# A change to a kernel

A Trainium2 kernel in Tile. Each change is traced through the code before it is run; then its result is given, and at the end why.

## The inputs

From the reference program:

~~~python
kernel_name = 'mk_recurrent_d1_jaxref_r4_987214'
_drawn_inputs = setup_inputs
def setup_inputs(seed: int=0):
    np.random.seed(seed)
    _w = jnp.asarray
    def _L0_attn_setup():
        import jax, jax.numpy as jnp
        import numpy as np
        import math
        FACTOR = 1
        key = jax.random.key(seed)
        x = jax.random.normal(key, (8, 128, 1024), dtype=jnp.float32)
        return {'x': x}
    _L0_attn_in = _L0_attn_setup()
    def _L0_ffn_setup():
        import jax, jax.numpy as jnp
        import numpy as np
        LORA_SCALING = 1.0 / 2.0
        def _qlora_linear(x, wq, A, B):
            w = jnp.tile(wq, (1, 4))
            base = x @ w.T
            lora = x @ A.T @ B.T
            return base + lora * LORA_SCALING
        key = jax.random.key(seed)
        ks = jax.random.split(key, 10)
        d, h, r = (1024, 2752, 2)
        return {'x': jax.random.normal(ks[0], (16, 1, d), dtype=jnp.float32), 'w1q': jax.random.normal(ks[1], (h, d // 4), dtype=jnp.float32) * 0.02, 'a1': jax.random.normal(ks[2], (r, d), dtype=jnp.float32) * 0.02, 'b1': jax.random.normal(ks[3], (h, r), dtype=jnp.float32) * 0.02, 'w3q': jax.random.normal(ks[4], (h, d // 4), dtype=jnp.float32) * 0.02, 'a3': jax.random.normal(ks[5], (r, d), dtype=jnp.float32) * 0.02, 'b3': jax.random.normal(ks[6], (h, r), dtype=jnp.float32) * 0.02, 'w2q': jax.random.normal(ks[7], (d, h // 4), dtype=jnp.float32) * 0.02, 'a2': jax.random.normal(ks[8], (r, h), dtype=jnp.float32) * 0.02, 'b2': jax.random.normal(ks[9], (d, r), dtype=jnp.float32) * 0.02}
    _L0_ffn_in = _L0_ffn_setup()
    _d = {'L0_attn_x': _L0_attn_in['x'], 'L0_ffn_w1q': _L0_ffn_in['w1q'], 'L0_ffn_a1': _L0_ffn_in['a1'], 'L0_ffn_b1': _L0_ffn_in['b1'], 'L0_ffn_w3q': _L0_ffn_in['w3q'], 'L0_ffn_a3': _L0_ffn_in['a3'], 'L0_ffn_b3': _L0_ffn_in['b3'], 'L0_ffn_w2q': _L0_ffn_in['w2q'], 'L0_ffn_a2': _L0_ffn_in['a2'], 'L0_ffn_b2': _L0_ffn_in['b2']}
    _x0 = _d['L0_attn_x']
    _d['L0_attn_x'] = jax.random.normal(jax.random.fold_in(jax.random.key(seed), 1), (2, 2048, 1024), dtype=_x0.dtype)
    del _x0
    return _d
def setup_inputs(seed=0):
    import zlib
    import numpy as np
    out = dict(_drawn_inputs(seed))
    spreads = {}
    factors = {'L0_ffn_a1': 8.0,
     'L0_ffn_b1': 8.0,
     'L0_ffn_a3': 8.0,
     'L0_ffn_b3': 8.0,
     'L0_ffn_a2': 8.0,
     'L0_ffn_b2': 8.0}
    for name, (base, spread) in spreads.items():
        noise = np.random.default_rng([zlib.crc32(name.encode()), seed]).standard_normal(out[name].shape)
        drawn = base * np.exp(spread * noise) if base else spread * noise
        out[name] = jnp.asarray(drawn.astype(out[name].dtype))
    for name, factor in factors.items():
        out[name] = (out[name] * factor).astype(out[name].dtype)
    return out
~~~

## The kernel

This version passes the check below.

~~~python
from contextlib import ExitStack
import concourse.bass as bass
import concourse.tile as tile
from concourse import mybir
from concourse._compat import with_exitstack
from concourse.masks import make_identity
F32 = mybir.dt.float32
U32 = mybir.dt.uint32
I32 = mybir.dt.int32
AF = mybir.ActivationFunctionType
ALU = mybir.AluOpType
L = 1024
H = 2752
Q1 = L // 4
Q2 = H // 4
TOP = 6
EPS = 1e-5
P = 128
RT = 4
NR = RT * P
NC = 6
NL = 129
FULL = 5
REST = Q2 - FULL * P
QF = FULL * P
MID = 2 * FULL
STEPS = MID + 1 + RT
ROLLS = 5
LEAD = 4
@with_exitstack
def block_kernel(ctx: ExitStack, tc: tile.TileContext, x, w13t, w0t, w5t, w2t, a13, b13, b5, a2t, tf, ti, pick, out):
    nc = tc.nc
    rows = x.shape[0]
    macros = rows // NR
    def pool(name, bufs, space=None):
        kw = {} if space is None else {"space": space}
        return ctx.enter_context(tc.tile_pool(name=name, bufs=bufs, **kw))
    const = pool("const", 1)
    p1 = pool("p1", 1)
    p2 = pool("p2", 2)
    p3 = pool("p3", 3)
    p5 = pool("p5", ROLLS)
    small = pool("small", 3)
    keep = pool("keep", 9)
    dram = pool("dram", 9, bass.MemoryType.DRAM)
    ps = pool("ps", 2, bass.MemoryType.PSUM)
    psf = pool("psf", 5, bass.MemoryType.PSUM)
    psu = pool("psu", 1, bass.MemoryType.PSUM)
    def bank(name):
        return ps.tile([P, 512], F32, tag="ps", name=name)
    def full(name):
        return psf.tile([P, 512], F32, tag="psf", name=name)
    ident = const.tile([P, P], F32)
    base = const.tile([P, 1], I32)
    basef = const.tile([P, 1], F32)
    mhalf = const.tile([P, 1], F32)
    tf_sb = const.tile([P, 8, P], F32)
    ti_sb = const.tile([P, 6, NL], F32)
    w13_sb = const.tile([P, FULL, 8, 2, P], F32)
    w5_sb = const.tile([P, 2, 4, P], F32)
    w2_sb = const.tile([P, NC, L], F32)
    b5_sb = const.tile([P, P], F32)
    b13_sb = const.tile([P, FULL, 8], F32)
    a2_sb = const.tile([P, 4 * NC, 2], F32)
    a13_sb = const.tile([P, 8, 32], F32)
    pick_sb = const.tile([P, P], F32)
    minus = const.tile([P, 1], F32)
    b = const.tile([P, 513], F32, name="b")
    def constants():
        nc.gpsimd.memset(mhalf, -0.5)
        nc.gpsimd.memset(minus, -1.0)
        nc.gpsimd.memset(minus[0:1, :], 0.0)
        nc.gpsimd.memset(b[:, 512:513], 0.0)
        make_identity(nc, ident)
        nc.gpsimd.iota(base, pattern=[[0, 1]], base=0, channel_multiplier=2 * L)
    def fold_b(b, bcs):
        at = lambda first, par, n: bass.AP(b.tensor, b.offset + first, [list(b.ap[0]), [par, 2], [n, P]])
        nc.gpsimd.tensor_tensor(bcs[:, 0:2, :], at(0, 1, 2), at(512, -1, -2), ALU.subtract)
        nc.gpsimd.tensor_tensor(bcs[:, 2:4, :], at(2, -1, 2), at(510, 1, -2), ALU.add)
    def lessen(w, w0):
        nc.vector.scalar_tensor_tensor(w(0), w0, minus, w(0), ALU.mult, ALU.add)
        nc.gpsimd.tensor_tensor(w(1), w(1), w0, ALU.subtract)
    def fold_a(a, yc, rest):
        half = lambda lo: a[:, lo : lo + 256].rearrange("p (n o) -> p o n", o=2)
        nc.vector.scalar_tensor_tensor(yc[:, 0:2, :], half(0), rest, half(256), ALU.subtract, ALU.add)
        nc.vector.tensor_tensor(yc[:, 2:4, :], half(0), half(256), ALU.subtract)
    def fold_lora(nat):
        pairs = p1.tile([P, 2, 8, 4], F32, tag="e2", name="a_pairs")
        nc.gpsimd.tensor_tensor(pairs, nat[:, 0], nat[:, 1], ALU.add)
        nc.gpsimd.memset(a13_sb, 0.0)
        whole = p1.tile([P, 8, 4], F32, tag="o2", name="a_whole")
        nc.gpsimd.tensor_tensor(whole[:, :2], pairs[:, 0, :2], pairs[:, 1, :2], ALU.add)
        nc.gpsimd.tensor_tensor(whole[:, 2:], pairs[:, 0, 2:], pairs[:, 1, 2:], ALU.subtract)
        nc.scalar.activation(a13_sb[:, :, :4], whole, AF.Copy, scale=0.125)
    class Corr:
        def __init__(self, m):
            self.m, self.x, self.scratch, self.parts, self.lag, self.w = m, {}, {}, {}, {}, None
        def load(self, r, pool=None, tag="x"):
            row = (self.m * RT + r) * P
            self.x[r] = (pool or p3).tile([P, L], F32, tag=tag, name=f"x_{self.m}_{r}")
            nc.sync.dma_start(self.x[r], x[row : row + P, :])
        def stats(self, r):
            n, xt = f"{self.m}_{r}", self.x[r]
            stats = small.tile([P, 2, 6], F32, tag="stats", name=f"stats_{n}")
            for h in range(2):
                nc.vector.bn_stats(stats[:, h, :], xt[:, h * 512 : (h + 1) * 512])
            mv = small.tile([P, 2], F32, tag="mv", name=f"mv_{n}")
            nc.vector.bn_aggr(mv, stats)
            var = small.tile([P, 1], F32, tag="var", name=f"var_{n}")
            nc.vector.tensor_scalar(var, mv[:, 1:2], EPS, None, ALU.add)
            rstd = small.tile([P, 1], F32, tag="rstd", name=f"rstd_{n}")
            nc.gpsimd.tensor_tensor(rstd, var, mhalf, ALU.pow)
            shift = small.tile([P, 1], F32, tag="shift", name=f"shift_{n}")
            nc.gpsimd.tensor_scalar(shift, mv[:, 0:1], rstd, -1.0, ALU.mult, ALU.mult)
            self.parts[r] = (shift, rstd)
        def norm(self, r, tags=("yc", "bcs")):
            n, xt = f"{self.m}_{r}", self.x[r]
            shift, rstd = self.parts[r]
            rest = small.tile([P, 1], F32, tag="rest", name=f"rest_{n}")
            nc.scalar.activation(xt, xt, AF.Identity, bias=shift, scale=rstd, accum_out=rest)
            nc.gpsimd.tensor_scalar(rest, rest, 1.0 / Q1, None, ALU.mult)
            a = p1.tile([P, 512], F32, tag="a", name=f"a_{n}")
            yc = p1.tile([P, 4, P], F32, tag=tags[0], name=f"yc_{n}")
            bcs = p1.tile([P, 4, P], F32, tag=tags[1], name=f"bcs_{n}")
            nc.vector.tensor_tensor(a, xt[:, :512], xt[:, 512:], ALU.add)
            fold_a(a, yc, rest)
            nc.gpsimd.tensor_tensor(b[:, :512], xt[:, :512], xt[:, 512:], ALU.subtract)
            fold_b(b[:, :], bcs)
            self.parts[r] = (yc, bcs)
        def save(self, r):
            scr = dram.tile([P, 2 * L], F32, tag="scr", name=f"scr_{self.m}_{r}")
            xt = self.x.pop(r)
            nc.sync.dma_start(scr[:, :L], xt)
            nc.sync.dma_start(scr[:, L:], xt)
            self.scratch[r] = scr
        def turn(self, r):
            m = self.m
            if r == 0:
                self.yT = p2.tile([P, 2, NR], F32, tag="yT", name=f"yT_{m}")
                self.cT = p1.tile([P, 2, NR], F32, tag="cT", name=f"cT_{m}")
                self.bT = p1.tile([P, 4, NR], F32, tag="bT", name=f"bT_{m}")
            cols = slice(r * P, (r + 1) * P)
            for i, src in enumerate(self.parts.pop(r)):
                t = bank(f"t{i}_{m}_{r}")
                for k in range(4):
                    nc.tensor.transpose(t[:, k * P : (k + 1) * P], src[:, k, :], ident)
                t3 = t.rearrange("p (k n) -> p k n", k=4)
                if i == 0:
                    nc.scalar.copy(self.yT[:, :, cols], t3[:, 0:2, :])
                    nc.scalar.copy(self.cT[:, :, cols], t3[:, 2:4, :])
                else:
                    nc.scalar.copy(self.bT[:, :, cols], t3)
        def lora_sum(self):
            acc = bank(f"ua_{self.m}")
            src = [self.yT[:, k, :] for k in range(2)] + [self.cT[:, k, :] for k in range(2)]
            src += [self.bT[:, k, :] for k in range(4)]
            for half in range(2):
                for g in range(4):
                    k = 4 * half + g
                    nc.tensor.matmul(
                        acc[32 * g : 32 * g + 32, :], lhsT=a13_sb[:, k, :], rhs=src[k], start=(half == 0), stop=(half == 1)
                    )
            self.some = p1.tile([P, NR], F32, tag="us", name=f"us_{self.m}")
            nc.scalar.copy(self.some, acc)
        def lora_spread(self):
            acc = bank(f"u_{self.m}")
            nc.tensor.matmul(acc, lhsT=pick_sb, rhs=self.some, start=True, stop=True)
            self.u = p1.tile([P, NR], F32, tag="u", name=f"u_{self.m}")
            nc.scalar.copy(self.u, acc)
        def lora_rows(self):
            rows = dram.tile([4, NR], F32, tag="rows", name=f"rows_{self.m}")
            nc.sync.dma_start(rows, self.u[0:4, :])
            self.yU = p1.tile([P, NR], F32, tag="yU", name=f"yU_{self.m}")
            nc.sync.dma_start(self.yU[1:, :], self.yT[1:, 0, :])
            nc.sync.dma_start(self.yU[0:1, :], self.u[2:3, :])
            nc.sync.dma_start(self.yT[0:1, 0, :], self.u[0:1, :])
            self.second = p1.tile([P, 2, NR], F32, tag="second", name=f"second_{self.m}")
            for i in range(2):
                nc.sync.dma_start(
                    self.second[:, i, :], bass.AP(rows.tensor, rows.offset + (2 * i + 1) * NR, [[0, P], [1, NR]])
                )
        def power(self, g, bank=bank):
            m = self.m
            src = (self.yT, self.cT, self.bT[:, 0:2, :], self.bT[:, 2:4, :])[g]
            e, o = bank(f"fe_{m}_{g}"), bank(f"fo_{m}_{g}")
            nc.tensor.matmul(e, lhsT=tf_sb[:, 2 * g, :], rhs=src[:, 0, :], start=True, stop=True)
            nc.tensor.matmul(o, lhsT=tf_sb[:, 2 * g + 1, :], rhs=src[:, 1, :], start=True, stop=True)
            if g == 0:
                self.pwy = p1.tile([P, 2, NR], F32, tag="pwy", name=f"pwy_{m}")
                to = self.pwy
            else:
                to = src
            ec = p1.tile([P, NR], F32, tag="ec", name=f"ec_{m}_{g}")
            e2 = p1.tile([P, NR], F32, tag="e2", name=f"e2_{m}_{g}")
            o2 = p1.tile([P, NR], F32, tag="o2", name=f"o2_{m}_{g}")
            nc.scalar.copy(ec, e)
            nc.scalar.activation(e2, e, AF.Square)
            nc.scalar.activation(o2, o, AF.Square)
            nc.vector.tensor_tensor(to[:, 1, :], ec, o, ALU.mult)
            nc.gpsimd.tensor_tensor(to[:, 0, :], e2, o2, ALU.add)
            if g == 3:
                nc.gpsimd.tensor_tensor(self.bT[:, 0:2, :], self.bT[:, 0:2, :], to, ALU.add)
        def lags(self, r):
            n = f"{self.m}_{r}"
            cols = slice(r * P, (r + 1) * P)
            pw = [t[:, k, cols] for t in (self.pwy, self.cT, self.bT) for k in range(2)]
            even, odd = bank(f"e_{n}"), bank(f"o_{n}")
            for acc, parts in ((odd, (2,)), (even, (0, 1))):
                for par in range(2):
                    for g in parts:
                        k = 2 * g + 1 - par
                        nc.tensor.matmul(
                            acc[:, par * NL : (par + 1) * NL], lhsT=pw[k], rhs=ti_sb[:, k, :],
                            start=(g == parts[0]), stop=(g == parts[-1]),
                        )
            oc = p1.tile([P, 2 * NL], F32, tag="oc", name=f"oc_{n}")
            nc.scalar.copy(oc, odd[:, : 2 * NL])
            corr = p1.tile([P, L], F32, tag="corr", name=f"corr_{n}")
            lag_at = lambda first, par, step, count: bass.AP(
                corr.tensor, corr.offset + first, [list(corr.ap[0]), [par, 2], [step, count]]
            )
            by_par = lambda t, count: t.rearrange("p (o n) -> p o n", o=2)[:, :, :count]
            nc.vector.tensor_tensor(
                lag_at(1, -1, 2, P), by_par(even[:, : 2 * NL], P), by_par(oc, P), ALU.add
            )
            nc.vector.tensor_tensor(
                lag_at(511, 1, -2, P), by_par(even[:, : 2 * NL], P), by_par(oc, P), ALU.subtract
            )
            nc.vector.tensor_tensor(corr[:, 256:257], even[:, 2 * NL - 1 : 2 * NL], oc[:, 2 * NL - 1 : 2 * NL], ALU.add)
            nc.scalar.copy(corr[:, 513:], bass.AP(corr.tensor, corr.offset + 511, [list(corr.ap[0]), [-1, 511]]))
            return corr
        def search(self, r, corr):
            n = f"{self.m}_{r}"
            if r == 0:
                self.top = small.tile([P, RT, 8], F32, tag="top", name=f"top_{self.m}")
            nc.vector.max(self.top[:, r, :], corr)
            where = small.tile([P, 8], U32, tag="where", name=f"where_{n}")
            nc.vector.max_index(where, self.top[:, r, :], corr)
            lag = keep.tile([P, 8], U32, tag="lag", name=f"lag_{n}")
            nc.vector.tensor_scalar(lag, where, float(L - 1), basef, ALU.min, ALU.add)
            self.lag[r] = lag
        def weights(self):
            m, top = self.m, self.top
            e = small.tile([P, RT, TOP], F32, tag="e", name=f"e6_{m}")
            total = small.tile([P, RT], F32, tag="total", name=f"total_{m}")
            first = bass.AP(top.tensor, top.offset, [list(top.ap[0]), [8, RT], [0, TOP]])
            nc.vector.tensor_tensor(e, top[:, :, :TOP], first, ALU.subtract)
            nc.scalar.activation(e, e, AF.Exp)
            nc.vector.reduce_sum(total, e, mybir.AxisListType.X)
            nc.vector.reciprocal(total, total)
            self.w = small.tile([P, RT, TOP], F32, tag="w", name=f"w_{m}")
            each = bass.AP(total.tensor, total.offset, [list(total.ap[0]), [1, RT], [0, TOP]])
            nc.vector.tensor_tensor(self.w, e, each, ALU.mult)
    class Gathers:
        def __init__(self):
            self.ready, self.flying, self.s = [], [], {}
        def add(self, st, r):
            self.ready += [(st, r, k) for k in range(TOP)]
        def begin(self):
            while self.ready and len(self.flying) < LEAD:
                st, r, k = self.ready.pop(0)
                g = p5.tile([P, L], F32, tag="roll", name=f"roll_{st.m}_{r}_{k}")
                nc.gpsimd.indirect_dma_start(
                    out=g, out_offset=None, in_=st.scratch[r].rearrange("p (n o) -> (p n) o", o=1),
                    in_offset=bass.IndirectOffsetOnAxis(ap=st.lag[r][:, k : k + 1], axis=0),
                )
                self.flying.append((st, r, k, g))
        def sum(self, count):
            for _ in range(count):
                if not self.flying:
                    self.begin()
                st, r, k, g = self.flying.pop(0)
                w = st.w[:, r, k : k + 1]
                if k == 0:
                    s = self.s[st.m, r] = p3.tile([P, L], F32, tag="s", name=f"s_{st.m}_{r}")
                    nc.scalar.activation(s, g, AF.Copy, scale=w)
                else:
                    s = self.s[st.m, r]
                    nc.vector.scalar_tensor_tensor(s, g, w, s, ALU.mult, ALU.add)
    class Ffn:
        def __init__(self, m, st):
            self.m, self.st = m, st
            self.zs, self.late, self.accs = {}, [], {}
        def start(self):
            self.zf = [p1.tile([P, NR], F32, tag=f"zf{c}", name=f"zf_{self.m}_{c}") for c in range(NC)]
            self.u2 = psu.tile([P, NR], F32, tag="u2", name=f"u2_{self.m}")
        def seed(self, i, which=(0, 1)):
            if i >= 4 * FULL:
                return
            c, j = divmod(i, 4)
            for wi in which:
                acc = full(f"gu_{self.m}_{c}_{j}_{wi}")
                q = 2 * j + wi
                nc.scalar.activation(acc, self.st.second[:, wi, :], AF.Copy, scale=b13_sb[:, c, q : q + 1])
                self.accs.setdefault(i, []).append(acc)
        def a2(self, c, zs, rows):
            for j, z in enumerate(zs):
                nc.tensor.matmul(
                    self.u2[32 * j : 32 * j + 2, :], lhsT=a2_sb[:rows, 4 * c + j, :], rhs=z[:rows, :],
                    start=(c == 0), stop=(c == FULL),
                )
        def flush(self):
            while self.late:
                self.late.pop(0)()
        def up(self, c, pair, mid, half):
            zs, zf, st = self.zs.setdefault(c, []), self.zf[c], self.st
            for jj in range(2):
                j = 2 * pair + jj
                accs = self.accs.pop(4 * c + j)
                for wi, acc in enumerate(accs):
                    for k in range(2):
                        y = (st.yT[:, 0, :], st.yU)[wi] if k == 0 else st.yT[:, 1, :]
                        nc.tensor.matmul(
                            acc, lhsT=w13_sb[:, c, 2 * j + wi, k, :], rhs=y, start=False, stop=(k == 1),
                            skip_group_check=True,
                        )
                z = p5.tile([P, NR], F32, tag="z", name=f"z_{self.m}_{c}_{j}")
                nc.scalar.activation(z, accs[0], AF.Silu)
                self.seed(4 * c + j + 2)
                nc.vector.tensor_tensor(z, z, accs[1], ALU.mult)
                zs.append(z)
                if j == 1:
                    nc.gpsimd.tensor_tensor(zf, zs[0], zs[1], ALU.add)
                elif j > 1:
                    nc.gpsimd.tensor_tensor(zf, zf, z, ALU.add)
                if jj == 0:
                    self.flush()
                    mid()
                    half()
            if pair == 1:
                self.late.append(lambda: self.a2(c, zs, P))
        def up_rest(self, mid, half):
            accs = []
            for j in range(4):
                acc = full(f"gu_{self.m}_{FULL}_{j}")
                for k in range(2):
                    nc.tensor.matmul(acc, lhsT=w5_sb[:, k, j, :], rhs=self.st.yT[:, k, :], start=(k == 0), stop=False)
                accs.append(acc)
                if j == 1:
                    self.flush()
                    mid()
                    half()
            for j, acc in enumerate(accs):
                at = slice(32 * j, 32 * j + 4)
                nc.tensor.matmul(acc, lhsT=b5_sb[at, :], rhs=self.st.u[at, :], start=False, stop=True)
            zs = self.zs[FULL] = []
            for j, acc in enumerate(accs):
                z = p5.tile([P, NR], F32, tag="z", name=f"z_{self.m}_{FULL}_{j}")
                nc.scalar.activation(z[:64, :], acc[:64, :], AF.Silu)
                nc.vector.tensor_tensor(z[:64, :], z[:64, :], acc[64:, :], ALU.mult)
                zs.append(z)
            self.late.append(lambda: self.a2(FULL, zs, 64))
            last = self.zf[FULL]
            nc.gpsimd.tensor_tensor(last[:64, :], zs[0][:64, :], zs[1][:64, :], ALU.add)
            nc.gpsimd.tensor_tensor(last[:64, :], last[:64, :], zs[2][:64, :], ALU.add)
            nc.vector.tensor_tensor(last[:64, :], last[:64, :], zs[3][:64, :], ALU.add)
        def lora_mid(self):
            self.flush()
            last = self.zf[FULL]
            for j in range(4):
                nc.vector.scalar_tensor_tensor(
                    last[0:2, :], self.u2[32 * j : 32 * j + 2, :], 0.5, last[0:2, :], ALU.mult, ALU.add
                )
            nc.scalar.copy(last[64:, :], last[:64, :])
        def down(self, r, mid, half):
            row = (self.m * RT + r) * P
            xs = []
            for d in range(2):
                xt = p2.tile([P, 512], F32, tag="x2", name=f"x2_{self.m}_{r}_{d}")
                nc.sync.dma_start(xt, x[row : row + P, d * 512 : (d + 1) * 512])
                xs.append(xt)
            accs = [full(f"y_{self.m}_{r}_{d}") for d in range(2)]
            rc = slice(r * P, (r + 1) * P)
            for d, acc in enumerate(accs):
                for c in range(FULL):
                    nc.tensor.matmul(
                        acc, lhsT=self.zf[c][:, rc], rhs=w2_sb[:, c, d * 512 : (d + 1) * 512], start=(c == 0), stop=False
                    )
                if d == 0:
                    if r == 0:
                        self.lora_mid()
                    mid()
                    half()
            for d, acc in enumerate(accs):
                at = slice(64 * d, 64 * d + 64)
                nc.tensor.matmul(
                    acc, lhsT=self.zf[FULL][at, rc], rhs=w2_sb[at, FULL, d * 512 : (d + 1) * 512], start=False, stop=True
                )
            return accs, xs
        def out(self, r, accs, xs, s):
            row = (self.m * RT + r) * P
            last = self.m == macros - 1 and r == RT - 1
            for d in range(2):
                cols = slice(d * 512, (d + 1) * 512)
                g = p2.tile([P, 512], F32, tag="g", name=f"g_{self.m}_{r}_{d}")
                nc.scalar.activation(g, accs[d], AF.Silu)
                nc.vector.tensor_tensor(g, s[:, cols], g, ALU.mult)
                (nc.vector if last else nc.gpsimd).tensor_tensor(g, g, xs[d], ALU.add)
                nc.sync.dma_start(out[row : row + P, cols], g)
    def plan(m, st, nxt, after, gathers, ffn_next):
        pre, mid, half, end = ([[] for _ in range(STEPS)] for _ in range(4))
        first = m == 0
        sums = [(1, 0)] * 7 + [(1, 2)] * 3 + [(1, 1), (0, 0), (2, 1), (2, 1), (0, 0)]
        sums[8] = (2, 2)
        sums[10] = (0, 0)
        sums[9] = (2, 2)
        if first:
            for r in range(RT):
                look(st, r, mid[1 + r], end[1 + r], gathers)
            end[RT].append(st.weights)
            sums = [(0, 0)] * 5 + [(1, 0)] * 2 + [(1, 1)] + [(2, 2)] * 2 + [(2, 1), (2, 1), (2, 1), (2, 1), (0, 0)]
            for c in range(1, FULL):
                if c > 1:
                    pre[c - 2].append(lambda c=c: load_first(c))
                end[c - 1].append(lambda c=c: lessen_part(c))
            pre[FULL - 2].append(lambda: load_first(FULL))
            end[FULL - 1].append(lambda: lessen_part(FULL))
        if nxt is not None:
            if first:
                loads, stats, norms, turns = (1, 2, 4, 5), (3, 4, 5, 6), (4, 5, 6, 7), (6, 7, 8, 9)
                tags = (("yc", "bcs"), ("e2", "o2")) * 2
            else:
                loads, stats, norms, turns = (None, None, 1, 3), (None, 1, 3, 5), (0, 2, 4, 6), (2, 4, 6, 8)
                tags = (("yc", "bcs"),) * RT
            for r in range(RT):
                if loads[r] is not None:
                    pre[loads[r]].append(lambda r=r: nxt.load(r))
                if stats[r] is not None:
                    end[stats[r]].append(lambda r=r: nxt.stats(r))
                end[norms[r]].append(lambda r=r: (nxt.norm(r, tags[r]), nxt.save(r)))
                pre[turns[r]].append(lambda r=r: nxt.turn(r))
            mid[8 + first].append(nxt.lora_sum)
            (mid[9] if first else pre[9]).append(lambda: nxt.power(0))
            (pre[10] if first else mid[9]).append(lambda: nxt.power(1))
            (mid[10] if first else pre[10]).append(lambda: nxt.power(2))
            (pre[11] if first else mid[10]).append(lambda: nxt.power(3))
            (mid[11] if first else pre[11]).extend([nxt.lora_spread, nxt.lora_rows])
            if first:
                ats, thens = (mid[12], pre[13], mid[13], mid[14]), (end[12], mid[13], end[13], end[14])
            else:
                ats, thens = mid[MID + 1 :], end[MID + 1 :]
            for r in range(RT):
                look(nxt, r, ats[r], thens[r], gathers)
            end[STEPS - 1].append(nxt.weights)
            mid[STEPS - 1].append(lambda: (ffn_next.seed(0), ffn_next.seed(1, (0,))))
            end[STEPS - 1].insert(0, lambda: ffn_next.seed(1, (1,)))
        if after is not None:
            pre[MID + 2].append(lambda: after.load(0))
            pre[MID + 4].append(lambda: after.load(1))
            end[MID + 4].append(lambda: after.stats(0))
        return pre, mid, half, end, sums
    def look(st, r, at, then, gathers):
        box = []
        at.append(lambda: box.append(st.lags(r)))
        then.append(lambda: (st.search(r, box.pop()), gathers.add(st, r)))
    first_times = {}
    def load_first(c):
        w0 = first_times[c] = p3.tile([P, 8, P], F32, tag="s", name=f"w0_{c}")
        if c < FULL:
            nc.sync.dma_start(w0, bass.AP(w0t.tensor, w0t.offset + c * 8 * P, [[0, P], [P, 8], [1, P]]))
        else:
            nc.sync.dma_start(w0[:, :4, :], bass.AP(w0t.tensor, w0t.offset + c * 8 * P, [[0, P], [P, 4], [1, P]]))
    def lessen_part(c):
        w0 = first_times.pop(c)
        if c < FULL:
            lessen(lambda k: w13_sb[:, c, :, k, :], w0)
        else:
            lessen(lambda k: w5_sb[:, k, :, :], w0[:, :4, :])
    with tc.manual_schedule():
        corrs = [Corr(m) for m in range(macros)] + [None, None]
        ffns = [Ffn(m, corrs[m]) for m in range(macros)] + [None]
        gathers = Gathers()
        st = corrs[0]
        st.load(0)
        nat = p1.tile([P, 2, 2, 8, 4], F32, tag="pwy", name="a_nat")
        nc.sync.dma_start(nat, a13)
        st.load(1)
        st.load(2)
        st.load(3, p3, "s")
        nc.sync.dma_start(pick_sb, pick)
        nc.sync.dma_start(tf_sb, tf)
        nc.sync.dma_start(w13_sb[:, 0], w13t[:, 0])
        load_first(0)
        nc.sync.dma_start(b13_sb, b13)
        nc.sync.dma_start(w13_sb[:, 1], w13t[:, 1])
        load_first(1)
        nc.sync.dma_start(ti_sb, ti)
        nc.sync.dma_start(a2_sb, a2t)
        nc.sync.dma_start(b5_sb, b5)
        constants()
        st.stats(0)
        st.stats(1)
        st.norm(0)
        st.stats(2)
        st.norm(1, ("zf0", "zf1"))
        st.turn(0)
        st.stats(3)
        fold_lora(nat)
        st.norm(2, ("zf2", "zf3"))
        st.turn(1)
        st.norm(3, ("zf4", "zf5"))
        st.turn(2)
        st.turn(3)
        nc.vector.tensor_copy(basef, base)
        lessen_part(0)
        st.lora_sum()
        st.power(0, full)
        st.lora_spread()
        st.lora_rows()
        for g in range(1, 4):
            st.power(g, full)
        for r in range(RT):
            st.save(r)
        for c in range(2, FULL):
            nc.sync.dma_start(w13_sb[:, c], w13t[:, c])
        nc.sync.dma_start(w5_sb, w5t)
        nc.sync.dma_start(w2_sb, w2t)
        ffns[0].seed(0)
        ffns[0].seed(1)
        for m in range(macros):
            ffn = ffns[m]
            ffn.start()
            pre, mid, half, end, sums = plan(m, corrs[m], corrs[m + 1], corrs[m + 2], gathers, ffns[m + 1])
            for p in range(STEPS):
                for f in pre[p]:
                    f()
                gathers.begin()
                middle = lambda p=p: [f() for f in mid[p]]
                def others(p=p):
                    gathers.sum(sums[p][0])
                    for f in half[p]:
                        f()
                if p < MID:
                    ffn.up(p // 2, p % 2, middle, others)
                elif p == MID:
                    ffn.up_rest(middle, others)
                else:
                    r = p - MID - 1
                    accs, xs = ffn.down(r, middle, others)
                    ffn.out(r, accs, xs, gathers.s.pop((m, r)))
                gathers.sum(sums[p][1])
                for f in end[p]:
                    f()
def _tables():
    import numpy as np
    def wave(f, t):
        return np.exp(-2j * np.pi * (np.outer(t, f) % L) / L)
    n, j, k = np.arange(P), np.arange(64), np.arange(65)
    blocks = []
    for par in range(2):
        w = wave(4 * k, 2 * n + par)
        real = w.real.copy()
        if par:
            real[:, 64] = w.imag[:, 64]
        blocks.append(np.concatenate([real, w.imag[:, 1:64]], 1))
    for par in range(2):
        w = wave(4 * j + 2, 2 * n + par)
        blocks.append(np.concatenate([w.real, w.imag], 1))
    odd = 2 * n + 1
    blocks += [wave(odd, 2 * n + par).real for par in range(2)]
    last = wave(odd, 2 * n + 2).imag
    last[-1] *= 0.5
    blocks += [last, wave(odd, 2 * n + 1).imag]
    weight = np.full(65, 4.0)
    weight[[0, 64]] = 2.0
    fy, wy = np.concatenate([4 * k, 4 * k[1:64]]), np.concatenate([weight, weight[1:64]])
    dy = np.where(fy == 256, 0.0, np.where(fy == 0, 4.0, 8.0))
    fc = np.tile(4 * j + 2, 2)
    back = []
    for f, even, cross in ((fy, wy, dy), (fc, 4.0, 8.0), (odd, 4.0, 8.0)):
        for lags, scale in ((2 * np.arange(NL), even), (2 * np.arange(NL) + 1, cross)):
            back.append((scale / L * wave(f, lags).real).T)
    return np.stack(blocks, 1).astype(np.float32), np.ascontiguousarray(np.stack(back, 1).astype(np.float32))
def kernel(**inputs):
    import numpy as np
    import concourse.bacc as bacc
    from concourse.bass_utils import run_bass_kernel_spmd
    f32 = np.float32
    v = {k[3:] if k == "L0_attn_x" else k[7:]: np.asarray(a) for k, a in inputs.items()}
    xin = np.ascontiguousarray(inputs["L0_attn_x"])
    w13 = np.stack([v[k].reshape(4, Q2, P, 2)[:, :QF].reshape(4, FULL, P, P, 2) for k in ("w1q", "w3q")])
    w13 = np.ascontiguousarray(w13.transpose(4, 2, 1, 0, 5, 3)).reshape(P, FULL, 8, 2, P)
    w0 = np.zeros((FULL + 1, 8, P), f32)
    w0[:FULL] = w13[0, :, :, 0]
    b = np.stack([v[k].reshape(4, Q2, 2)[:, :QF].reshape(4, FULL, P, 2) for k in ("b1", "b3")])
    b = b.transpose(4, 2, 1, 0, 3).reshape(2, FULL, 8, P)
    w13[0, :, :, 0] = b[0]
    b13 = np.ascontiguousarray(b[1].transpose(2, 0, 1))
    w5 = np.zeros((P, 2, 4, P), f32)
    for name, to in (("w1q", 2), ("w3q", 66)):
        w5[..., to : to + REST] = v[name].reshape(4, Q2, P, 2)[:, QF:].transpose(2, 3, 0, 1)
    w0[FULL, :4] = w5[0, 0]
    w5[0, 0] = 0
    w2t = np.zeros((P, NC, L), f32)
    w2t[:, :FULL] = v["w2q"].T[:QF].reshape(FULL, P, L).transpose(1, 0, 2)
    for to in (0, 64):
        w2t[to : to + 2, FULL] = v["b2"].T
        w2t[to + 2 : to + 2 + REST, FULL] = v["w2q"].T[QF:]
    a13 = np.zeros((P, 4, 8, 4), f32)
    both = np.concatenate([v["a1"], v["a3"]]).T
    n = np.arange(P)
    for par in range(2):
        k, at = 2 * n + par, (2 * n + 2, 2 * n + 1)[par]
        for part in (par, 2 + par):
            for i, t in enumerate((k, k + 256, k + 512, k + 768)):
                a13[:, 2 * (i % 2) + i // 2, part] = both[t]
        for i, t in enumerate((k, k + 512, -k, 512 - k)):
            a13[:, 2 * (i % 2) + i // 2, 4 + par] = both[t % L]
        for i, t in enumerate((at, at + 512, 512 - at, -at)):
            a13[:, 2 * (i % 2) + i // 2, 6 + par] = both[t % L]
    a13[-1, [1, 3], 6] = 0
    a13 = a13.reshape(P, 2, 2, 8, 4).transpose(0, 2, 1, 3, 4).copy()
    pick = np.zeros((P, P), f32)
    b5 = np.zeros((P, P), f32)
    a2t = np.zeros((P, 4 * NC, 2), f32)
    b1, b3 = (v[k].T.reshape(2, 4, Q2) for k in ("b1", "b3"))
    for i in range(4):
        at = 32 * i
        for g in range(4):
            pick[32 * g + np.arange(4), 32 * i + np.arange(4)] = 1.0
        b5[at : at + 2, 2 : 2 + REST] = b1[:, i, QF:]
        b5[at + 2 : at + 4, 66 : 66 + REST] = b3[:, i, QF:]
    a2 = v["a2"].T.reshape(4, Q2, 2)
    for j in range(4):
        for c in range(FULL):
            a2t[:, 4 * c + j] = a2[j, c * P : (c + 1) * P]
        a2t[2 : 2 + REST, 4 * FULL + j] = a2[j, QF:]
    tf, ti = _tables()
    arrays = {
        "x": xin.reshape(-1, L), "w13t": w13, "w0t": w0, "w5t": w5, "w2t": w2t,
        "a13": a13, "b13": b13, "b5": b5, "a2t": a2t, "tf": tf, "ti": ti, "pick": pick,
    }
    nc = bacc.Bacc("TRN2", target_bir_lowering=False, num_devices=1)
    args = [nc.dram_tensor(f"in_{k}", a.shape, F32, kind="ExternalInput").ap() for k, a in arrays.items()]
    args.append(nc.dram_tensor("out_0", arrays["x"].shape, F32, kind="ExternalOutput").ap())
    with tile.TileContext(nc) as tc:
        block_kernel(tc, *args)
    r = run_bass_kernel_spmd(nc, [{f"in_{k}": a for k, a in arrays.items()}], core_ids=[0])
    return r.results[0]["out_0"].reshape(xin.shape)
~~~

## The check

Each version is built for the chip and then run in the instruction-level simulator with its race detector on. The run must end, and the outputs must be finite and agree with the reference within bounds. A version can fail by a data race, a semaphore race, a deadlock, NaN or inf, wrong values, a read of memory that it has not written, or a refusal by the build. The simulator fills memory that was never written with NaN and refuses most reads of bytes that still belong to an earlier tile. Tile gives a tile its slot at its first write; tiles of one tag take their slots in the order in which the code first writes them, while other ready work may be reordered; a deadlock over slots is found when the kernel is built.

## Change 1, to the kernel above

~~~diff
--- before.py
+++ after.py
@@ -167,19 +167,105 @@
             nc.tensor.matmul(acc, lhsT=pick_sb, rhs=self.some, start=True, stop=True)
             self.u = p1.tile([P, NR], F32, tag="u", name=f"u_{self.m}")
             nc.scalar.copy(self.u, acc)
-        def lora_rows(self):
             rows = dram.tile([4, NR], F32, tag="rows", name=f"rows_{self.m}")
             nc.sync.dma_start(rows, self.u[0:4, :])
-            self.yU = p1.tile([P, NR], F32, tag="yU", name=f"yU_{self.m}")
-            nc.sync.dma_start(self.yU[1:, :], self.yT[1:, 0, :])
-            nc.sync.dma_start(self.yU[0:1, :], self.u[2:3, :])
-            nc.sync.dma_start(self.yT[0:1, 0, :], self.u[0:1, :])
             self.second = p1.tile([P, 2, NR], F32, tag="second", name=f"second_{self.m}")
             for i in range(2):
                 nc.sync.dma_start(
                     self.second[:, i, :], bass.AP(rows.tensor, rows.offset + (2 * i + 1) * NR, [[0, P], [1, NR]])
                 )
-        def power(self, g, bank=bank):
+            nc.scalar.copy(self.yT[0:1, 0, :], acc[0:1, :])
+            nc.scalar.copy(self.yU[0:1, :], acc[32:33, :])
+        def again(self):
+            self.yU = p1.tile([P, NR], F32, tag="yU", name=f"yU_{self.m}")
+            nc.scalar.copy(self.yU, self.yT[:, 0, :])
+        def norm_first(self, r, b, yc):
+            xt = self.x[r]
+            shift, rstd = self.parts[r]
+            rest = small.tile([P, 1], F32, tag="rest", name=f"rest_{self.m}_{r}")
+            nc.scalar.activation(xt, xt, AF.Identity, bias=shift, scale=rstd, accum_out=rest)
+            nc.gpsimd.tensor_scalar(rest, rest, 1.0 / Q1, None, ALU.mult)
+            a = p1.tile([P, 512], F32, tag="a", name=f"a_{self.m}_{r}")
+            nc.vector.tensor_tensor(b[:, :512], xt[:, :512], xt[:, 512:], ALU.subtract)
+            nc.vector.tensor_tensor(a, xt[:, :512], xt[:, 512:], ALU.add)
+            fold_a(a, yc, rest)
+            self.parts[r] = (b, yc)
+        def back_first(self, r, back):
+            b = self.parts[r][0]
+            nc.scalar.copy(back, bass.AP(b.tensor, b.offset + 512, [list(b.ap[0]), [-1, 257]]))
+            self.parts[r] += (back,)
+        def turn_first(self, r, signs):
+            m = self.m
+            if r == 0:
+                self.yT = p2.tile([P, 2, NR], F32, tag="yT", name=f"yT_{m}")
+                self.cT = p1.tile([P, 2, NR], F32, tag="cT", name=f"cT_{m}")
+                self.bT = p1.tile([P, 4, NR], F32, tag="bT", name=f"bT_{m}")
+                self.some = p1.tile([P, NR], F32, tag="us", name=f"us_{m}")
+            cols = slice(r * P, (r + 1) * P)
+            b, yc, back = self.parts.pop(r)
+            t = full(f"t1_{m}_{r}")
+            for k, (at, sign) in enumerate(((0, 1), (1, 1), (2, 0), (1, 0))):
+                for h, (src, e) in enumerate(((b, ident), (back, signs[sign]))):
+                    times = bass.AP(src.tensor, src.offset + at, [list(src.ap[0]), [2, P]])
+                    nc.tensor.matmul(t[:, k * P : (k + 1) * P], lhsT=times, rhs=e, start=(h == 0), stop=(h == 1))
+            nc.scalar.copy(self.bT[:, :, cols], t.rearrange("p (k n) -> p k n", k=4))
+            t = full(f"t0_{m}_{r}")
+            for k in range(4):
+                nc.tensor.transpose(t[:, k * P : (k + 1) * P], yc[:, k, :], ident)
+            t3 = t.rearrange("p (k n) -> p k n", k=4)
+            nc.scalar.copy(self.yT[:, :, cols], t3[:, 0:2, :])
+            nc.scalar.copy(self.cT[:, :, cols], t3[:, 2:4, :])
+        def lora_sum_first(self, r, count):
+            cols = slice(r * P, (r + count) * P)
+            acc = bank(f"ua_{self.m}_{r}")
+            src = [self.yT[:, k, cols] for k in range(2)] + [self.cT[:, k, cols] for k in range(2)]
+            src += [self.bT[:, k, cols] for k in range(4)]
+            for half in range(2):
+                for g in range(4):
+                    k = 4 * half + g
+                    nc.tensor.matmul(
+                        acc[32 * g : 32 * g + 32, : count * P], lhsT=a13_sb[:, k, :], rhs=src[k],
+                        start=(half == 0), stop=(half == 1),
+                    )
+            nc.scalar.copy(self.some[:, cols], acc[:, : count * P])
+        def lora_first(self, ffn):
+            m = self.m
+            self.yU = p1.tile([P, NR], F32, tag="yU", name=f"yU_{m}")
+            nc.gpsimd.tensor_copy(self.yU, self.yT[:, 0, :])
+            self.second = p1.tile([P, 2, NR], F32, tag="second", name=f"second_{m}")
+            self.u = p1.tile([P, NR], F32, tag="u", name=f"u_{m}")
+            self.pwy = p1.tile([P, 2, NR], F32, tag="pwy", name=f"pwy_{m}")
+            ec = p1.tile([P, NR], F32, tag="ec", name=f"ec_{m}_0")
+            e2 = p1.tile([P, NR], F32, tag="e2", name=f"e2_{m}_0")
+            o2 = p1.tile([P, NR], F32, tag="o2", name=f"o2_{m}_0")
+            def on_all(i):
+                acc = full(f"second_{m}_{i}")
+                col = pick_sb[:, 2 * i + 1 : 2 * i + 2]
+                every = bass.AP(col.tensor, col.offset, [list(col.ap[0]), [0, P]])
+                nc.tensor.matmul(acc, lhsT=every, rhs=self.some, start=True, stop=True)
+                return acc
+            e = full(f"fe_{m}_0")
+            nc.tensor.matmul(e, lhsT=tf_sb[:, 0, :], rhs=self.yT[:, 0, :], start=True, stop=True)
+            nc.scalar.copy(ec, e)
+            nc.scalar.activation(e2, e, AF.Square)
+            gate = on_all(0)
+            nc.vector.tensor_copy(self.second[:, 0, :], gate)
+            ffn.seed(0, (0,))
+            acc = full(f"u_{m}")
+            nc.tensor.matmul(acc, lhsT=pick_sb, rhs=self.some, start=True, stop=True)
+            nc.vector.tensor_copy(self.yT[0:1, 0, :], acc[0:1, :])
+            nc.vector.tensor_copy(self.yU[0:1, :], acc[32:33, :])
+            nc.vector.tensor_copy(self.u, acc)
+            o = full(f"fo_{m}_0")
+            nc.tensor.matmul(o, lhsT=tf_sb[:, 1, :], rhs=self.yT[:, 1, :], start=True, stop=True)
+            nc.vector.tensor_tensor(self.pwy[:, 1, :], ec, o, ALU.mult)
+            up = on_all(1)
+            nc.scalar.copy(self.second[:, 1, :], up)
+            ffn.seed(0, (1,))
+            nc.scalar.activation(o2, o, AF.Square)
+            nc.gpsimd.tensor_tensor(self.pwy[:, 0, :], e2, o2, ALU.add)
+            ffn.seed(1)
+        def power(self, g):
             m = self.m
             src = (self.yT, self.cT, self.bT[:, 0:2, :], self.bT[:, 2:4, :])[g]
             e, o = bank(f"fe_{m}_{g}"), bank(f"fo_{m}_{g}")
@@ -282,8 +368,11 @@
             self.m, self.st = m, st
             self.zs, self.late, self.accs = {}, [], {}
         def start(self):
-            self.zf = [p1.tile([P, NR], F32, tag=f"zf{c}", name=f"zf_{self.m}_{c}") for c in range(NC)]
+            self.zf = {}
             self.u2 = psu.tile([P, NR], F32, tag="u2", name=f"u2_{self.m}")
+        def sum_of(self, c):
+            self.zf[c] = p1.tile([P, NR], F32, tag=f"zf{c}", name=f"zf_{self.m}_{c}")
+            return self.zf[c]
         def seed(self, i, which=(0, 1)):
             if i >= 4 * FULL:
                 return
@@ -303,7 +392,7 @@
             while self.late:
                 self.late.pop(0)()
         def up(self, c, pair, mid, half):
-            zs, zf, st = self.zs.setdefault(c, []), self.zf[c], self.st
+            zs, st = self.zs.setdefault(c, []), self.st
             for jj in range(2):
                 j = 2 * pair + jj
                 accs = self.accs.pop(4 * c + j)
@@ -320,9 +409,9 @@
                 nc.vector.tensor_tensor(z, z, accs[1], ALU.mult)
                 zs.append(z)
                 if j == 1:
-                    nc.gpsimd.tensor_tensor(zf, zs[0], zs[1], ALU.add)
+                    nc.gpsimd.tensor_tensor(self.sum_of(c), zs[0], zs[1], ALU.add)
                 elif j > 1:
-                    nc.gpsimd.tensor_tensor(zf, zf, z, ALU.add)
+                    nc.gpsimd.tensor_tensor(self.zf[c], self.zf[c], z, ALU.add)
                 if jj == 0:
                     self.flush()
                     mid()
@@ -350,7 +439,7 @@
                 nc.vector.tensor_tensor(z[:64, :], z[:64, :], acc[64:, :], ALU.mult)
                 zs.append(z)
             self.late.append(lambda: self.a2(FULL, zs, 64))
-            last = self.zf[FULL]
+            last = self.sum_of(FULL)
             nc.gpsimd.tensor_tensor(last[:64, :], zs[0][:64, :], zs[1][:64, :], ALU.add)
             nc.gpsimd.tensor_tensor(last[:64, :], last[:64, :], zs[2][:64, :], ALU.add)
             nc.vector.tensor_tensor(last[:64, :], last[:64, :], zs[3][:64, :], ALU.add)
@@ -405,22 +494,23 @@
         sums[10] = (0, 0)
         sums[9] = (2, 2)
         if first:
+            sums = [(0, 0)] * 6 + [(1, 0), (1, 1)] + [(2, 1)] * 6 + [(3, 0)]
+            mid[0].append(lambda: st.power(1))
+            pre[1].append(lambda: st.power(2))
+            mid[1].append(lambda: st.power(3))
             for r in range(RT):
-                look(st, r, mid[1 + r], end[1 + r], gathers)
-            end[RT].append(st.weights)
-            sums = [(0, 0)] * 5 + [(1, 0)] * 2 + [(1, 1)] + [(2, 2)] * 2 + [(2, 1), (2, 1), (2, 1), (2, 1), (0, 0)]
-            for c in range(1, FULL):
-                if c > 1:
-                    pre[c - 2].append(lambda c=c: load_first(c))
-                end[c - 1].append(lambda c=c: lessen_part(c))
-            pre[FULL - 2].append(lambda: load_first(FULL))
-            end[FULL - 1].append(lambda: lessen_part(FULL))
+                look(st, r, mid[2 + r], end[2 + r], gathers)
+            end[1 + RT].append(st.weights)
+            for c in range(2, FULL + 1):
+                pre[(0, 1, 3, 5)[c - 2]].append(lambda c=c: load_first(c))
+            for c in range(1, FULL + 1):
+                end[2 * c - 2].append(lambda c=c: lessen_part(c))
         if nxt is not None:
             if first:
-                loads, stats, norms, turns = (1, 2, 4, 5), (3, 4, 5, 6), (4, 5, 6, 7), (6, 7, 8, 9)
-                tags = (("yc", "bcs"), ("e2", "o2")) * 2
+                loads, stats, norms, turns = (None, None, None, 3), (0, 1, 3, 5), (0, 1, 5, 6), (pre[6], mid[6], pre[7], pre[8])
+                tags = (("yc", "bcs"), ("zf4", "zf5"), ("e2", "o2"), ("yc", "bcs"))
             else:
-                loads, stats, norms, turns = (None, None, 1, 3), (None, 1, 3, 5), (0, 2, 4, 6), (2, 4, 6, 8)
+                loads, stats, norms, turns = (None, None, 1, 3), (None, 1, 3, 5), (0, 2, 4, 6), (pre[2], pre[4], pre[6], pre[8])
                 tags = (("yc", "bcs"),) * RT
             for r in range(RT):
                 if loads[r] is not None:
@@ -428,19 +518,15 @@
                 if stats[r] is not None:
                     end[stats[r]].append(lambda r=r: nxt.stats(r))
                 end[norms[r]].append(lambda r=r: (nxt.norm(r, tags[r]), nxt.save(r)))
-                pre[turns[r]].append(lambda r=r: nxt.turn(r))
-            mid[8 + first].append(nxt.lora_sum)
-            (mid[9] if first else pre[9]).append(lambda: nxt.power(0))
-            (pre[10] if first else mid[9]).append(lambda: nxt.power(1))
-            (mid[10] if first else pre[10]).append(lambda: nxt.power(2))
-            (pre[11] if first else mid[10]).append(lambda: nxt.power(3))
-            (mid[11] if first else pre[11]).extend([nxt.lora_spread, nxt.lora_rows])
-            if first:
-                ats, thens = (mid[12], pre[13], mid[13], mid[14]), (end[12], mid[13], end[13], end[14])
-            else:
-                ats, thens = mid[MID + 1 :], end[MID + 1 :]
+                turns[r].append(lambda r=r: nxt.turn(r))
+            mid[8].extend([nxt.again, nxt.lora_sum])
+            pre[9].append(lambda: nxt.power(0))
+            mid[9].append(lambda: nxt.power(1))
+            pre[10].append(lambda: nxt.power(2))
+            mid[10].append(lambda: nxt.power(3))
+            pre[11].append(nxt.lora_spread)
             for r in range(RT):
-                look(nxt, r, ats[r], thens[r], gathers)
+                look(nxt, r, mid[MID + 1 + r], end[MID + 1 + r], gathers)
             end[STEPS - 1].append(nxt.weights)
             mid[STEPS - 1].append(lambda: (ffn_next.seed(0), ffn_next.seed(1, (0,))))
             end[STEPS - 1].insert(0, lambda: ffn_next.seed(1, (1,)))
@@ -470,11 +556,11 @@
         corrs = [Corr(m) for m in range(macros)] + [None, None]
         ffns = [Ffn(m, corrs[m]) for m in range(macros)] + [None]
         gathers = Gathers()
-        st = corrs[0]
+        st, then = corrs[:2]
         st.load(0)
+        st.load(1)
         nat = p1.tile([P, 2, 2, 8, 4], F32, tag="pwy", name="a_nat")
         nc.sync.dma_start(nat, a13)
-        st.load(1)
         st.load(2)
         st.load(3, p3, "s")
         nc.sync.dma_start(pick_sb, pick)
@@ -487,36 +573,44 @@
         nc.sync.dma_start(ti_sb, ti)
         nc.sync.dma_start(a2_sb, a2t)
         nc.sync.dma_start(b5_sb, b5)
+        wide = p1.tile([P, L], F32, tag="corr", name="b_other")
+        negative = p1.tile([P, P], F32, tag="zf1", name="negative")
         constants()
+        nc.gpsimd.memset(wide[:, 512:513], 0.0)
+        nc.gpsimd.tensor_scalar(negative, ident, -1.0, None, ALU.mult)
+        fold_lora(nat)
+        bs = (b[:, :], wide[:, :])
+        ycs = [p1.tile([P, 4, P], F32, tag=tag, name=f"yc_{tag}") for tag in ("yc", "zf0")]
+        backs = [p1.tile([P, 257], F32, tag=tag, name=f"back_{tag}") for tag in ("bcs", "zf2")]
+        norm = lambda r: (st.norm_first(r, bs[r % 2], ycs[r % 2]), st.save(r))
         st.stats(0)
         st.stats(1)
-        st.norm(0)
+        norm(0)
+        st.back_first(0, backs[0][:, :])
         st.stats(2)
-        st.norm(1, ("zf0", "zf1"))
-        st.turn(0)
-        st.stats(3)
-        fold_lora(nat)
-        st.norm(2, ("zf2", "zf3"))
-        st.turn(1)
-        st.norm(3, ("zf4", "zf5"))
-        st.turn(2)
-        st.turn(3)
+        norm(1)
+        for r in range(RT):
+            st.turn_first(r, (ident, negative))
+            if r + 1 < RT:
+                st.back_first(r + 1, backs[(r + 1) % 2][:, :])
+            if r + 3 < RT:
+                st.stats(r + 3)
+            if r + 2 < RT:
+                norm(r + 2)
+            if r == 2:
+                st.lora_sum_first(0, 3)
+        st.lora_sum_first(3, 1)
         nc.vector.tensor_copy(basef, base)
         lessen_part(0)
-        st.lora_sum()
-        st.power(0, full)
-        st.lora_spread()
-        st.lora_rows()
-        for g in range(1, 4):
-            st.power(g, full)
-        for r in range(RT):
-            st.save(r)
-        for c in range(2, FULL):
+        then.load(0)
+        then.load(1)
+        nc.sync.dma_start(w13_sb[:, 2], w13t[:, 2])
+        then.load(2)
+        for c in range(3, FULL):
             nc.sync.dma_start(w13_sb[:, c], w13t[:, c])
         nc.sync.dma_start(w5_sb, w5t)
         nc.sync.dma_start(w2_sb, w2t)
-        ffns[0].seed(0)
-        ffns[0].seed(1)
+        st.lora_first(ffns[0])
         for m in range(macros):
             ffn = ffns[m]
             ffn.start()
@@ -615,11 +709,11 @@
     a2t = np.zeros((P, 4 * NC, 2), f32)
     b1, b3 = (v[k].T.reshape(2, 4, Q2) for k in ("b1", "b3"))
     for i in range(4):
-        at = 32 * i
+        at, own = 32 * i, 2 * (i == 1)
         for g in range(4):
-            pick[32 * g + np.arange(4), 32 * i + np.arange(4)] = 1.0
-        b5[at : at + 2, 2 : 2 + REST] = b1[:, i, QF:]
-        b5[at + 2 : at + 4, 66 : 66 + REST] = b3[:, i, QF:]
+            pick[32 * g + np.arange(4), at + (np.arange(4) ^ own)] = 1.0
+        b5[at + own : at + own + 2, 2 : 2 + REST] = b1[:, i, QF:]
+        b5[at + 2 - own : at + 4 - own, 66 : 66 + REST] = b3[:, i, QF:]
     a2 = v["a2"].T.reshape(4, Q2, 2)
     for j in range(4):
         for c in range(FULL):
~~~

### Trace

1. The diff, hunk by hunk.
- `lora_spread` absorbs `lora_rows`: rows 0 of `yT` and `yU` now come from `acc[0:1]` and `acc[32:33]`. Tags are `u`, `rows`, `second`, `ps`.
- New `again`: allocates `yU` (pool `p1`, one slot) and copies `yT[:, 0, :]` on ScalarE.
- New `norm_first`, `back_first`, `turn_first`, `lora_sum_first`, `lora_first` for macro 0. Tags are `rest`, `a`, `yT`, `cT`, `bT`, `psf`, `ps`, `us`, `yU`, `second`, `u`, `pwy`, `ec`, `e2`, `o2`.
- `power` loses its `bank` argument.
- `zf` tiles are made at first use through `sum_of`.
- `plan`: new sums, loads, norms and turns; `again` and `lora_sum` at `mid[8]`; powers at steps 9 and 10; `lora_spread` at `pre[11]`.
- Prologue: `wide` on tag `corr`, `negative` on `zf1`, `ycs` on `yc` and `zf0`, `backs` on `bcs` and `zf2`; next-macro loads moved early.
- Host: group 1 of `pick` and `b5` is permuted by XOR 2.

2. Host permutation. For i=1, `own` is 2, so `pick[32g+p, 32+(p^2)] = 1`. Column 32 takes p=2, so `acc[32]` is u2, the value `yU` row 0 held before. Rows 34 and 35 carry u0 and u1, and `b5[34:36]` holds b1. Rows 32 and 33 carry u2 and u3, and `b5[32:34]` holds b3. DRAM `rows` comes from group 0, which is unpermuted. Columns 1 and 3 used by `on_all` give u1 and u3. The values agree.

3. The b fold in `turn_first`. `back[n] = b[512-n]` for n from 0 to 256. For k=0 the sum is b[2n] - b[512-2n]; k=1 gives b[2n+1] - b[511-2n]; k=2 gives b[2n+2] + b[510-2n]; k=3 gives b[2n+1] + b[511-2n]. These equal `fold_b`. The last index is 2+254=256, inside 257 columns. Element 512 is zeroed for both `b` and `wide`. Each k closes its own start/stop pair before the next start, and a start clears bits, not data. The arithmetic closes.

4. Borrowed slots in the prologue. Is `wide` on `corr` dead before the first `lags`? Its last reader is `turn_first(3)`, and `lags` starts at `mid[2]`. `yc_zf0` and `negative` also end there, before `sum_of(0)` and `sum_of(1)`. In macro 0, `norm` of row block 1 uses `zf4`/`zf5` from `end[1]` to the turn in `mid[6]`, and `sum_of(4)` comes at step 8. `e2`/`o2` are taken at `end[5]`, turned at `pre[7]`, and needed again by `power(0)` at `pre[9]`. These close.

5. Tag `s`, three slots. x_0_3, w0_0 and w0_1 fill them. `load_first(2)` follows the save of x_0_3, 3 follows `lessen_part(0)`, 4 at `pre[3]` follows `lessen_part(1)` at `end[0]`, and 5 at `pre[5]` follows `lessen_part(2)` at `end[2]`. At step 6, w0_4, w0_5 and s_0_0 are live, three in all. The cumulative sums after steps 6 to 14 are 1, 3, 6, 9, 12, 15, 18, 21, 24. Each `out` needs 6, 12, 18 and 24 by steps 11, 12, 13 and 14, and has them.

6. `lora_first` ordering. The `fe` matmul and the GpSimd copy into `yU` read `yT` row 0 before the VectorE write of that row, in program order on tracked tiles. `psf` holds four seeded tiles at the end, with five slots. `second[:, 0]` is written before `seed(0, (0,))`. Space closes.

7. Written bits under the seeds. Seeded accumulators use `start=False`, and ScalarE writes do not set the bits. The Trainium skill's PSUM page says a start clears the whole bank's bits in the written quadrants and that a later matmul overwrites where a bit is clear. The old prologue ran eight 512-wide power matmuls over the five `psf` slots. Now eight turn tiles come first, each written in four 128-column groups, so if each group's first write carries a start only the last 128 columns keep their bits. Then come `fe`, `second_0` and the first seed. In slot rotation the turn tiles take 0,1,2,3,4,0,1,2, `fe` takes 3, `second_0` takes 4, and `gu_0_0_0_0` takes 0, last used by `t0_0_2`. Its seed would then be overwritten over 384 columns. This is a possible wrong-value fault; it depends on the slot picked and on the transpose's flag, which the printed lines do not show. It would appear only in a run.

8. `again` and the single `yU` slot. Old `yU` (macro m) is read in `up` by `y = (st.yT[:, 0, :], st.yU)[wi] if k == 0`, for tile i = 4c+j from 0 to 19. Step 8 is `up(4, 0)`, tiles 16 and 17; step 9 is `up(4, 1)`, tiles 18 and 19. `mid()` runs after tile 16. So `nxt.again` at `mid[8]` writes the new `yU` while tiles 17, 18 and 19 still have to read the old one. The old code first wrote the new `yU` at step 11, after all of them.

9. Can those reads finish while the copy waits? The copy is `nc.scalar.copy(self.yU, self.yT[:, 0, :])` on ScalarE, and the code sits under `tc.manual_schedule()`. Tiles 17 and 18 were seeded before it: seed(17) at tile 15, seed(18) at tile 16. Tile 19 is seeded by `self.seed(4 * c + j + 2)` at tile 17, a ScalarE activation written after the copy. The Trainium skill's TensorE page makes the ScalarE queue strict FIFO. So the copy waits for tile 19's matmul, the matmul waits for its seed, and the seed is behind the copy.

10. A second chain meets earlier. `lora_sum` follows `again` in `mid[8]`; its PSUM tile is freed by `nc.scalar.copy(self.some, acc)`, also behind the stuck copy. `power(0)` at `pre[9]` wants two `ps` tiles from a pool of two, and its matmuls precede tile 18's on TensorE. TensorE therefore stalls before tiles 18 and 19, both readers of the old `yU`. The cycle closes in macro 0 and in every later macro with a successor.

11. Does any other order escape it? Only hoisting seed(19) and the `some` copy above the `yU` copy on ScalarE would. Under a schedule that keeps the written order, this cannot happen. The other one-slot tags pass the same test: `u` and `second` are rewritten at `pre[11]`, after `up_rest` and seed(19), and in macro 0 `cT`/`bT` at `pre[6]`, after the `lags` of `mid[5]`.

12. Weighing. The `yU` slot cycle is met when slots are assigned, before any value is computed, and follows from the written order. The lost seed bits of step 7 come second and are conditional. The forecast is a deadlock over the `yU` slot, found at build; wrong values are the alternative if the builder reorders around it.

Verdict before the run: it deadlocks (chance of passing: 8 in 100).

### Result

The version deadlocked.

~~~text
DeadlockException: Deadlock detected!
Tile yU_1_940 (needed by I-941, InstTensorCopy from kernel.py::181) is waiting for a slot of tag 'yU' of pool 'p1' (bufs=1); all of that tag's slots are held by yU_0_349.
Tile fo_1_0_972 (needed by I-974, InstMatmult from kernel.py::273) is waiting for a slot of tag 'ps' of pool 'ps' (bufs=2); all of that tag's slots are held by fe_1_0_971, ua_1_942.
If the tiles on a line above must be live at the same time, raise bufs= for their tag or give some of them another tag.
  line 730, in kernel: with tile.TileContext(nc) as tc:
~~~

## Trying a fix

Steps 8 and 9 found this: yU_1_940 needs the slot that yU_0_349 holds for tiles 17 to 19, while seed(19) stands behind its copy. The fo_1_0_972 line, with fe_1_0_971 and ua_1_942 holding ps, is step 10's second chain. The copy must follow tile 19.

~~~diff
--- before.py
+++ after.py
@@ -520,10 +520,10 @@
                 end[norms[r]].append(lambda r=r: (nxt.norm(r, tags[r]), nxt.save(r)))
                 turns[r].append(lambda r=r: nxt.turn(r))
-            mid[8].extend([nxt.again, nxt.lora_sum])
+            mid[8].append(nxt.lora_sum)
             pre[9].append(lambda: nxt.power(0))
             mid[9].append(lambda: nxt.power(1))
             pre[10].append(lambda: nxt.power(2))
             mid[10].append(lambda: nxt.power(3))
-            pre[11].append(nxt.lora_spread)
+            pre[11].extend([nxt.again, nxt.lora_spread])
             for r in range(RT):
                 look(nxt, r, mid[MID + 1 + r], end[MID + 1 + r], gathers)
~~~

At pre[11] every read of the old yU has been issued, since up_rest reads only yT, and the copy still precedes the row 0 writes in lora_spread. With ScalarE unblocked, ua is evacuated and power(0) gets both ps slots. No tile is added. The main risk is step 7: a first seed placed on a bank whose written bits are partly clear would lose its value, which this deadlock would have hidden. Chance of passing: 70 in 100.

The patched version passed the check.

The run confirms that the cycle is gone and that step 7's doubt did not fail the check; the patched version was not run on a chip. The patch cures the fault. It puts the first write of the new `yU` back at step 11 and keeps the rest of the change; `pre[10]` would also follow tile 19. The forecast's "up_rest reads only yT" is false: it also reads `self.st.u[at, :]`, though not `yU`.

## Why change 1 failed

The deciding rule is the message's: a tag with one slot makes the new tile wait for the old one's release. That the queues keep the written order is likely from `tc.manual_schedule()` and fits the message. Before the change, `lora_rows` made the new `yU` at step 11, after the last tile that reads the old one and its seed.

On a chip. The build stops while the instructions are being ordered, so no program exists and nothing reaches a chip.

The trace in hindsight. The trace's verdict was right, and steps 8 to 10 decided it. One claim of step 11 is false: hoisting seed(19) and the `some` copy would not be enough. `power(1)` at `mid[9]` stands before tile 19 on TensorE and needs the `ps` slots of `fe` and `fo` of `power(0)`, whose ScalarE readers are also behind the `yU` copy. The verdict does not rest on that claim. Step 7 rested on a guessed slot and an unprinted transpose flag. The patched version keeps those lines and passed, so that doubt did not show as a failure in the simulator; on a chip it is not run. The claim in step 10 about later macros was not reached by the failing build. Steps 9 and 11 lean on the schedule keeping written order, which the result supports.

To carry over. When a change moves the first write of a one-slot tile earlier in a software-pipelined loop, list every later reader of the old tile. Then check whether anything those readers need, such as a seed, or a PSUM tile ahead of them on TensorE, is queued behind the new write.
